# A change to a kernel

A Trainium2 kernel in raw Bass. Each change is traced through the code before it is run; then its result is given, and at the end why.

## The inputs

From the reference program:

~~~python
kernel_name = 'mk_sandwich_d1_jaxref_r8_84cd4a'
~~~

The reference program's inputs, by name, type and shape:

~~~text
L0_attn_x: float32 [8, 512, 128]
L0_attn_norm_g: float32 [128]
L0_attn_norm_b: float32 [128]
L0_attn_Wq: float32 [128, 1024]
L0_attn_Wkv: float32 [128, 2048]
L0_attn_q_scale: float32 [64]
L0_attn_k_scale: float32 [64]
L0_attn_null_kv: float32 [16, 4, 64]
L0_attn_Wout: float32 [1024, 128]
L0_ffn_weight: float32 [128, 128]
L0_ffn_bias: float32 [128]
~~~

## The kernel

This version passes the check below. Parts that the changes do not touch are left out, as marked.

~~~python
from contextlib import ExitStack
import concourse.bass as bass
from concourse import mybir
F32 = mybir.dt.float32
F32R = mybir.dt.float32r
ALU = mybir.AluOpType
ACT = mybir.ActivationFunctionType
AX = mybir.AxisListType
B, N, DIM = 8, 512, 128
H, DH, NNULL = 16, 64, 2
PAIRS = H // 2
TT = N // 128
KT = (N + NNULL + 127) // 128
KCOLS = KT * 128
# ... lines 15 to 18 left out
KEYS = N + NNULL
BOUND = 64.0
DIST = 384 + N + NNULL
EPS = 1e-5
Q0 = [max(0, 128 * kt - NNULL) for kt in range(KT)]
QN = [N - q for q in Q0]
PCOL = [sum(QN[:kt]) for kt in range(KT)]
PW = sum(QN)
CHUNKS = [(0,), (1,), (2, 3, 4)]
NC = len(CHUNKS)
CW = [sum(QN[kt] for kt in c) for c in CHUNKS]
# ... lines 30 to 36 stand in the diff
    if first:
        uses = [("wd", 0) if k[0] == "xd" else k for k in uses if k[0] not in ("y", "f")]
# ... lines 39 to 62 stand in the diff
    def __init__(self, b, first=False, last=False):
        self.b, self.first, self.last = b, first, last
        self.uses = bank_uses(first, last)
        if first:
            self.start, self.before = [len(u) for u in USES_PRO], USES_PRO
        else:
            self.start = [(b - 1) * len(loop) + (len(pro) + len(one)) for pro, one, loop in
                          zip(USES_PRO, bank_uses(True, False), bank_uses(False, False))]
            self.before = bank_uses(False, False)
        self.shift = PAIRS
    def _at(self, bank, key):
        if key in self.uses[bank]:
            return self.start[bank] + self.uses[bank].index(key)
        before = self.before[bank]
        return self.start[bank] - (len(before) - before.index((key[0], key[1] + self.shift)))
# ... lines 78 to 87 stand in the diff
        return slot(table, u, self.first, self.last)
    def ahead(self, v):
        return v < PAIRS or not self.last
    def behind(self, v):
        return v >= 0 or not self.first
    def pair(self, v):
        return self.b * PAIRS + v
class Prologue(Body):
# ... lines 96 to 101 stand in the diff
        self.b, self.first, self.last = B - 1, False, True
        self.uses, self.before, self.shift = USES_TAIL, last.uses, 0
        self.start = [s + len(u) for s, u in zip(last.start, last.uses)]
def every_batch(eng, prologue, body, tail):
    prologue(Prologue())
    body(Body(0, first=True))
    with eng.Fori(1, B - 1) as b:
        body(Body(b))
    body(Body(B - 1, last=True))
    tail(Tail())
def wait_apart(eng, sem, value, carrier):
    eng.wait_ge(sem, value)
    if not isinstance(value, int):
        eng.sem_inc(carrier, 1)
DVE_STEPS_PRO, DVE_STEPS_FIRST, DVE_STEPS_LOOP = 20, 30, 58
def layer(nc, ins, out):
# ... lines 118 to 120 left out
    with ExitStack() as ctx:
        def sb(name, shape, dt=F32):
            return ctx.enter_context(nc.sbuf_tensor(name, shape, dt))
# ... lines 124 to 133 left out
        w_q, w_k, w_v = (split(n, [128, H * DH]) for n in ("w_q", "w_k", "w_v"))
# ... lines 135 to 142 left out
        x_in = sb("x_in", [128, TT, DIM])
        x1 = sb("x1", [128, TT, DIM])
        stats, mv = sb("stats", [128, TT, 6]), sb("mv", [128, TT, 2])
        var, lnv, rstd = sb("var", [128, TT]), sb("lnv", [128, TT]), sb("rstd", [128, TT])
        fstats, fmv = sb("fstats", [128, TT, 6]), sb("fmv", [128, TT, 2])
        fvar, flnv, frstd = sb("fvar", [128, TT]), sb("flnv", [128, TT]), sb("frstd", [128, TT])
        xln, xn = sb("xln", [128, TT, DIM]), sb("xn", [128, TT, DIM])
        xlnT = split("xlnT", [128, KCOLS])
        xnT = split("xnT", [128, N])
        k_hi, k_lo = split("k", [128, PAIRS, KEYS])
        q_hi, q_lo = [[sb(f"q_{part}{s}", [128, N], F32R) for s in range(2)] for part in ("hi", "lo")]
        k_rows = sb("k_rows", [128, PAIRS * KEYS], F32R)
        q_rows = [sb(f"q_rows{s}", [128, N], F32R) for s in range(2)]
# ... lines 156 to 163 stand in the diff
        w_in = heads[:, 0:6, :].rearrange("p (w a) n -> p w (a n)", w=3)
        y_sb, u_sb, tmp = (sb(n, [128, TT, DIM]) for n in ("y_sb", "u_sb", "tmp"))
        amax, scl, rscl = sb("amax", [128, TT * 4]), sb("scl", [128, TT * 4]), sb("rscl", [128, TT * 4])
        g_x, g_s, g_h, g_y = (sb(n, [128, N]) for n in ("g_x", "g_s", "g_h", "g_y"))
        scale_rows, large = sb("scale_rows", [1, 2 * DH]), sb("large", [1, 1])
        is_large = sb("is_large", [1, 1], mybir.dt.int32)
        def flat(t):
# ... lines 171 to 174 left out
        ps_work = psum("ps_work", [128, 3, 512])
        consts_in, late_in = sem("consts_in"), sem("late_in")
        weights_in = [sem(f"weights_in{i}") for i in range(3)]
# ... lines 178 to 180 left out
        w_high, w_low = sem("w_high"), sem("w_low")
        work_filled = [sem(f"work_filled{i}") for i in range(3)]
        work_evacuated = [sem(f"work_evacuated{i}") for i in range(3)]
        x_high = [sem(f"x_high{k}") for k in range(2)]
        xn_split = sem("xn_split")
        squared, reduced, ss_ln, rooted = sem("squared"), sem("reduced"), sem("ss_ln"), sem("rooted")
# ... lines 187 to 201 left out
        qk_scaled = sem("qk_scaled")
# ... lines 203 to 230 left out
        HALF = [slice(0, DH), slice(DH, 128)]
        BIAS = [slice(0, PAD + 1), slice(DH, DH + PAD + 1)]
        block = ctx.enter_context(nc.Block())
        @block.sync
        def _(sp):
            x_t = x.rearrange("b (t p) d -> b p t d", p=128)
            out_t = out.rearrange("b (t p) d -> b p t d", p=128)
            def one(t, b):
                return t[bass.ds(b, 1)].rearrange("b p t d -> p (b t) d")
            for i, t in enumerate((q_scale, k_scale)):
                sp.dma_start(scale_rows[:, DH * i:DH * i + DH], t.rearrange("(a n) -> a n", a=1)).then_inc(scales_in, 16)
            sp.dma_start(x_in[:], one(x_t, 0)).then_inc(x_loaded, 16)
            sp.dma_start(w_in[:, 0, :], wq).then_inc(weights_in[0], 16)
            sp.dma_start(w_in[:, 1, :], wkv[:, 0:1024]).then_inc(weights_in[1], 16)
            sp.dma_start(ident[:], c_ident).then_inc(consts_in, 16)
            sp.dma_start(ones2[:], c_ones2).then_inc(consts_in, 16)
            sp.dma_start(g_sb[:], norm_g.rearrange("(p a) -> p a", a=1)).then_inc(consts_in, 16)
            sp.dma_start(b_sb[:], norm_b.rearrange("(p a) -> p a", a=1)).then_inc(consts_in, 16)
            for rows in HALF:
                sp.dma_start(qs_sb[rows, :], q_scale.rearrange("(p a) -> p a", a=1)).then_inc(consts_in, 16)
                sp.dma_start(ks_sb[rows, :], k_scale.rearrange("(p a) -> p a", a=1)).then_inc(consts_in, 16)
            sp.dma_start(w_in[:, 2, :], wkv[:, 1024:2048]).then_inc(weights_in[2], 16)
            sp.dma_start(key_bias[:], c_bias).then_inc(late_in, 16)
            sp.dma_start(wf_sb[:], weight).then_inc(late_in, 16)
            sp.dma_start(bias_sb[:], bias.partition_broadcast(128)).then_inc(late_in, 16)
            null4 = null_kv.rearrange("(u a) (n c) d -> c n u a d", a=2, c=2)
            sp.wait_ge(cleared, 1)
            sp.dma_start(null_v[0:NNULL, :], null4[1].rearrange("n u a d -> n (u a) d")).then_inc(late_in, 16)
            sp.dma_start(wout_sb[:], wout.rearrange("(u p) n -> p u n", p=128)).then_inc(wout_in, 16)
            def search():
                nulls = null_kv.rearrange("h c (d a) -> h c d a", a=1)
                sp.dma_start(s_dist, c_dist).then_inc(s_dist_in, 16)
                def one_pair(b, u, i):
                    sp.dma_start(s_x[:], one(x_t, b)).then_inc(s_loaded, 16)
                    sp.dma_start(s_wq, wq[:, bass.ds(u * 128, 128)]).then_inc(s_loaded, 16)
                    sp.dma_start(s_wk, wkv[:, bass.ds(u * 128, 128)]).then_inc(s_loaded, 16)
                    for half in range(2):
                        for n in range(NNULL):
                            src = nulls[bass.ds(u * 2 + half, 1), 2 * n].rearrange("h d a -> (h d) a")
                            sp.dma_start(s_k[HALF[half], n:n + 1], src, allow_slow_non_contiguous=True) \
                                .then_inc(s_loaded, 16)
                    sp.dma_start(s_slopes, c_slopes[bass.ds(u * 2, 2)].partition_broadcast(128)).then_inc(s_loaded, 16)
                    sp.wait_ge(s_maxima, i + 1)
                    for half in range(2):
                        sp.dma_start(maxima[bass.ds(i, 1), half].rearrange("a (t p) -> p (a t)", p=128),
                                     s_neg[:, TT * half:TT * half + TT], allow_slow_non_contiguous=True).then_inc(s_stored, 16)
                each_pair(sp, one_pair)
                sp.wait_ge(s_stored, S_ROUNDS * 32)
            if_large(sp, search)
            def store(b):
                sp.dma_start(one(out_t, b), out_sb[:].rearrange("p (t d) -> p t d", d=DIM)).then_inc(out_stored, 16)
            def load_x1(b):
                sp.dma_start(x1[:], one(x_t, b)).then_inc(x1_loaded, 16)
            def prologue(c):
                load_x1(0)
            def body(c):
                if not c.last:
                    sp.wait_ge(normed, c.b * 2 + 1)
                    sp.dma_start(x_in[:], one(x_t, c.b + 1)).then_inc(x_loaded, 16)
                if not c.first:
                    sp.wait_ge(out_ready, c.b)
                    store(c.b - 1)
                    load_x1(c.b)
            def tail(c):
                sp.wait_ge(out_ready, B)
# ... lines 296 to 299 left out
        def _(pool):
# ... lines 301 to 314 left out
            def mask(c, u, j):
                for half in range(2):
# ... lines 317 to 321 left out
                    for kt in CHUNKS[j]:
                        if kt > 0:
                            width = min(128, QN[kt])
                            tk = p[:, PCOL[kt]:PCOL[kt] + width]
                            last = pool.affine_select(out=tk, in_=tk, compare_op=ALU.is_ge, fill=0.0,
# ... lines 327 to 338 left out
            def add_rest(c, u):
                for half in range(2):
                    p, a = probs[u % 2][half], added[u % 2][half]
                    pool.wait_ge(masked, c.pair(u) * 2 + half + 1)
                    for kt in range(2, KT):
                        at = Q0[kt] - Q0[1]
# ... lines 345 to 351 left out
            def set_rows(c, v):
                if not isinstance(c, Prologue):
                    wait_apart(pool, scored, (c.pair(v) - 1) * 2 * NC, pool_waited)
                with pool.If(large_flag > 0):
                    for half in range(2):
                        row = DH * half + MAX_ROW
                        pool.dma_start(q_rows[v % 2][row:row + 1, :], maxima[bass.ds(c.pair(v), 1), half]).then_inc(max_in, 16)
                    wait_apart(pool, max_in, c.pair(v) * 32 + 32, pool_waited)
# ... lines 360 to 377 left out
        def _(act):
            act.preload_act_table_set("natural_log_exp_and_others")
            def search():
                def one_pair(b, u, i):
                    for k in range(2):
# ... lines 383 to 385 left out
                        act.activation(rstd[:], lnv[:], ACT.Exp, scale=-0.5).then_inc(s_rstd, 1)
                    act.wait_ge(s_summed, i + 1)
                    act.activation(s_qr, ps_work[:, 2, :], ACT.Ln)
                    act.activation(s_kr[:, NNULL:NNULL + N], ps_heads[:], ACT.Ln)
                    act.activation(s_kr[:, 0:NNULL], ps_work[:, 0, 0:NNULL], ACT.Ln).then_inc(s_ln, 1)
                    act.wait_ge(s_ln, i * 3 + 3)
                    act.activation(s_qr, s_qr, ACT.Exp, scale=-0.5)
                    act.activation(s_kr, s_kr, ACT.Exp, scale=-0.5).then_inc(s_roots, 1)
                each_pair(act, one_pair)
            if_large(act, search)
            def exps(c, u, j):
                p0, v = PCOL[CHUNKS[j][0]], u % PAIRS
                for half in range(2):
                    k = (u * NC + j) * 2 + half
                    act.wait_ge(scored, c.b * (PAIRS * 2 * NC) + k + 1)
                    if j == 0 and half == 0 and c.behind(u - 2):
# ... lines 402 to 416 stand in the diff
                act.activation(r_s[:], ps_work[:, TURN, :], ACT.Ln).then_inc(work_evacuated[TURN], 1)
                act.wait_ge(work_evacuated[TURN], n + 1)
                act.activation(r_s[:], r_s[:], ACT.Exp, scale=-1.0).then_inc(root_ready, 1)
            def high_q(c, v):
                act.wait_ge(work_filled[TURN], c.n("qT", v) + 1)
                if not isinstance(c, Prologue):
                    act.wait_ge(scored, (c.pair(v) - 1) * 2 * NC)
                act.activation(q_hi[v % 2][:], ps_work[:, TURN, :], ACT.Copy, scale=qk_scale[:, 0:1]).then_inc(q_high, 1)
            def high_k(c, v):
                act.wait_ge(work_filled[TURN], c.n("kT", v) + 1)
                act.activation(k_hi[:, v % PAIRS, NNULL:NNULL + N], ps_work[:, TURN, :], ACT.Copy).then_inc(k_high, 1)
            def rstd_of(ready, k, v, ln, ln_done, dst, done):
# ... lines 429 to 431 left out
                act.activation(dst[:], ln[:], ACT.Exp, scale=-0.5).then_inc(done, 1)
            def high_x(c, k):
                n, bank = c.w("xT", k)
                act.wait_ge(work_filled[bank], n + 1)
                if k == 0:
                    act.activation(xlnT[0][:, NNULL:NNULL + N], ps_work[:, bank, :], ACT.Copy).then_inc(x_high[0], 1)
                else:
                    act.activation(xnT_f, ps_work[:, bank, :], ACT.Identity, bias=b_sb[:, 0:1], scale=g_sb[:, 0:1]) \
                        .then_inc(work_evacuated[bank], 1)
                    act.wait_ge(work_evacuated[bank], n + 1)
                    act.activation(xnT[0][:], xnT_f, ACT.Copy).then_inc(x_high[1], 1)
            def evacuate_work(c, uses):
                for what, t in uses:
                    if what == "xT":
                        high_x(c, t)
                    if what in ("v0", "v1") and t > 0:
                        n, bank = c.w(what, t)
                        cols = slice(0, 512) if what == "v0" else slice(512, 1024)
                        act.wait_ge(work_filled[bank], n + 1)
                        act.activation(v_sb[:, t, cols], ps_work[:, bank, :], ACT.Copy).then_inc(work_evacuated[bank], 1)
            def split_weights(k, parts):
                act.wait_ge(weights_in[k], 16)
                act.activation(parts[0][:], w_in[:, k, :], ACT.Copy).then_inc(w_high, 1)
            def prologue(c):
                rstd_of(var_ready, 0, var, lnv, var_ln, rstd, rstd_ready)
                rstd_of(var_ready, 1, var, lnv, var_ln, rstd, rstd_ready)
                split_weights(0, w_q)
                split_weights(1, w_k)
                act.wait_ge(work_evacuated[1], c.w("null", 0)[0] + 1)
                act.activation(null_r[:], null_sq[:], ACT.Ln).then_inc(null_ln, 1)
                act.wait_ge(null_ln, 1)
                act.activation(null_r[:], null_r[:], ACT.Exp, scale=-0.5).then_inc(null_r_ready, 1)
                act.wait_ge(cleared, 2)
# ... lines 465 to 477 stand in the diff
                for u in STEPS:
                    if c.behind(u - 1):
# ... lines 480 to 502 stand in the diff
                for k in range(3):
                    rstd_of(fvar_ready, (B - 1) * 3 + k, fvar, flnv, fvar_ln, frstd, frstd_ready)
            every_batch(act, prologue, body, tail)
        @block.tensor
        def _(pe):
            def search():
                def one_pair(b, u, i):
                    pe.wait_ge(s_turn, i + 1)
                    for k, src in enumerate((xln, xn)):
                        for t in range(TT):
                            mm = pe.transpose(ps_work[:, k, 128 * t:128 * t + 128], src[:, t, :], ident[:])
                    mm.then_inc(s_turned, 1)
                    pe.wait_ge(s_features, i + 1)
                    pe.matmul(ps_work[:, 0, :], s_wq, s_xnT, start=True, stop=True)
                    pe.matmul(ps_work[:, 1, :], s_wk, s_xT, start=True, stop=True).then_inc(s_projected, 1)
# ... lines 518 to 520 left out
                    pe.matmul(ps_work[:, 0, 0:NNULL], ones2[:], s_kr[:, 0:NNULL], start=True, stop=True).then_inc(s_summed, 1)
                    pe.wait_ge(s_operands, i + 1)
                    for half in range(2):
                        for t in range(TT):
                            n = half * TT + t
                            if n > 1:
                                pe.wait_ge(s_read, i * 2 * TT + n - 1)
                            q = s_q[HALF[half], 128 * t:128 * t + 128]
                            at = 2 * (n % 2)
# ... lines 530 to 535 left out
            def use_work(c, *key):
                n, bank = c.w(*key)
                if not (isinstance(n, int) and n < 1):
                    pe.wait_ge(work_evacuated[bank], n)
                return ps_work[:, bank, :]
            def filled(c, *key):
                return work_filled[c.w(*key)[1]]
            def product(out_, a, b_):
# ... lines 544 to 573 stand in the diff
                    at_keys = u * KEYS + 128 * kt
                    end = min(128 * kt + 128, KEYS)
                    tiles = [k_hi[:, u, 128 * kt:end], k_lo[:, u, 128 * kt:end],
                             k_hi[:, u, 128 * kt:end], k_rows[:, at_keys:at_keys + end - 128 * kt]]
                    parts = list(zip(tiles, (q_hi, q_hi, q_lo, q_rows), (HALF, HALF, HALF, BIAS)))
                    for n, (kk, qq, rows) in enumerate(parts):
                        for half in range(2):
                            o = ps_scores[0:end - 128 * kt, (k + half) % 4, at:at + QN[kt]]
                            mm = pe.matmul(o, kk[rows[half], :], qq[u % 2][rows[half], Q0[kt]:],
                                           start=(n == 0), stop=(n == len(parts) - 1))
                            if kt == CHUNKS[j][-1] and n == len(parts) - 1:
                                mm.then_inc(scored, 1)
                    at += QN[kt]
            def weigh(c, u):
# ... lines 588 to 591 left out
                for kt in range(KT):
                    for half in range(2):
                        h0 = DH * (2 * (u % PAIRS) + half)
                        mm = pe.matmul(ps_heads[HALF[half], Q0[kt]:], v_sb[:, kt, h0:h0 + DH],
                                       probs[u % 2][half][:, PCOL[kt]:PCOL[kt] + QN[kt]],
                                       start=(kt == 0), stop=(kt == KT - 1))
                mm.then_inc(weighted, 1)
            def sums(c, u):
                o = use_work(c, "sum", u)
                pe.wait_ge(summed, c.pair(u) * 2 + 2)
                for half in range(2):
                    pe.matmul(o[HALF[half], 0:Q0[1]], ones[:], probs[u % 2][half][:, 0:Q0[1]], start=True, stop=True)
                for half in range(2):
                    mm = pe.matmul(o[HALF[half], Q0[1]:], ones[:], added[u % 2][half][:], start=True, stop=True)
                mm.then_inc(work_filled[TURN], 1)
            def value_tile(c, half, t):
                o = use_work(c, f"v{half}", t)
                product(o, [p[:, 128 * t:128 * t + 128] for p in xlnT],
                        [w[:, 512 * half:512 * half + 512] for w in w_v]).then_inc(filled(c, f"v{half}", t), 1)
            def transposes(o, src, done):
                for t in range(TT):
                    mm = pe.transpose(o[:, 128 * t:128 * t + 128], src(t), ident[:])
                mm.then_inc(done, 1)
            def turn_x(c, b, k):
                src = (xln, xn)[k]
# ... lines 617 to 620 left out
            def add_out(o, t, pairs):
                for v in pairs:
                    mm = pe.matmul(o, heads[:, v, 128 * t:128 * t + 128], wout_sb[:, v, :],
                                   start=(v == 0), stop=(v == PAIRS - 1))
                return mm
            def project_out(c, k):
                pe.wait_ge(headed, c.pair(0))
                o = use_work(c, "y", k)
                for i in range(2):
                    mm = add_out(o[:, 128 * i:128 * i + 128], 2 * k + i, range(PAIRS))
                mm.then_inc(filled(c, "y", k), 1)
# ... lines 632 to 634 left out
            def linear(c):
                o = use_work(c, "f", 0)
                pe.wait_ge(work_evacuated[0], c.w("xd", 0)[0] + 1)
                for t in range(TT):
                    mm = pe.matmul(o[:, 128 * t:128 * t + 128], xdT[:, 128 * t:128 * t + 128], wdT[:],
                                   start=True, stop=True)
                mm.then_inc(filled(c, "f", 0), 1)
            def prologue(c):
                pe.wait_ge(consts_in, 16 * N_CONST)
                o = use_work(c, "null", 0)
                pe.wait_ge(null_ready, 1)
                pe.matmul(o[:, 0:PAIRS * NNULL], ones2[:], null_sq[:].rearrange("p u n -> p (u n)"),
# ... lines 647 to 659 stand in the diff
                pe.wait_ge(late_in, 16 * N_LATE)
            def fill(c, uses):
                for what, t in uses:
                    if what == "v0":
                        value_tile(c, 0, t)
                    if what == "v1":
                        value_tile(c, 1, t)
                    if what == "y":
                        project_out(c, t)
                    if what == "xd":
                        turn_xd(c, c.b - 1)
                    if what == "wd":
                        pe.wait_ge(wd_ready, 1)
                        pe.transpose(use_work(c, "wd", 0)[:, 0:128], wd_sb, ident[:]).then_inc(work_filled[0], 1)
                    if what == "f":
                        linear(c)
                    if what == "xT":
                        turn_x(c, c.b + 1, t)
            def body(c):
# ... lines 679 to 699 stand in the diff
                pe.wait_ge(headed, c.pair(PAIRS - 2))
                for t in range(TT):
                    add_out(ps_scores[:, t, 0:DIM], t, range(PAIRS - 2))
                weigh(c, PAIRS - 1)
                sums(c, PAIRS - 1)
                pe.wait_ge(headed, c.pair(PAIRS - 1))
                for t in range(TT):
                    add_out(ps_scores[:, t, 0:DIM], t, [PAIRS - 2])
                pe.wait_ge(headed, c.pair(PAIRS))
                for t in range(TT):
                    mm = add_out(ps_scores[:, t, 0:DIM], t, [PAIRS - 1])
                mm.then_inc(y_summed, 1)
# ... lines 712 to 715 left out
        def _(dve):
            own = Steps(dve, step, dve_waited)
            stepped, settle = own.stepped, own.settle
            def fetch(c, *key):
                n, bank = c.w(*key)
                dve.wait_ge(work_filled[bank], n + 1)
                return ps_work[:, bank, :]
            dve.wait_ge(scales_in, 32)
            dve.tensor_tensor(scale_rows[:, 0:DH], scale_rows[:, 0:DH], scale_rows[:, DH:2 * DH], ALU.mult).then_inc(found, 1)
            dve.wait_ge(found, 1)
            dve.tensor_reduce(large[:], scale_rows[:, 0:DH], AX.X, ALU.max, apply_absolute_value=True).then_inc(found, 1)
            dve.wait_ge(found, 2)
            dve.tensor_scalar(is_large[:], large[:], BOUND / SCALE, None, ALU.is_gt).then_inc(large_found, 1)
            def search():
# ... lines 730 to 733 left out
                def one_pair(b, u, i):
# ... lines 735 to 764 left out
                    for half in range(2):
                        for t in range(TT):
                            n = half * TT + t
                            dve.wait_ge(s_scored, i * 2 * TT + n + 1)
                            at = 2 * (n % 2)
# ... lines 770 to 779 left out
                dve.tensor_tensor(qk_scale[:], qs_sb[:], ks_sb[:], ALU.mult).then_inc(found, 1)
                dve.wait_ge(found, 3)
                dve.tensor_scalar(qk_scale[:], qk_scale[:], SCALE, None, ALU.mult).then_inc(found, 1)
# ... lines 783 to 795 left out
            def standardise(dst, src, agg, r):
                for t in range(TT):
                    last = dve.tensor_scalar(dst[:, t, :], src[:, t, :], agg[:, t, 0:1], r[:, t:t + 1],
# ... lines 799 to 811 left out
            def evacuate_x(c, k):
                mid = slice(NNULL, NNULL + N)
                if k == 0:
                    src = fetch(c, "xT", 0)
                    dve.wait_ge(x_high[0], c.b + 2)
                    dve.tensor_tensor(xlnT[1][:, mid], src, xlnT[0][:, mid], ALU.subtract).then_inc(evacuated(c, "xT", k), 1)
                else:
                    dve.wait_ge(x_high[1], c.b + 2)
                    dve.tensor_tensor(xnT[1][:], xnT_f, xnT[0][:], ALU.subtract).then_inc(xn_split, 1)
            def evacuate_v(c, half, t):
                cols = slice(512 * half, 512 * half + 512)
                src = fetch(c, f"v{half}", t)
                if t == 0:
                    ins_ = dve.tensor_tensor(v_sb[:, 0, cols], src, null_v[:, cols], ALU.add)
# ... lines 826 to 844 stand in the diff
                src = fetch(c, "kT", v)
                dve.wait_ge(k_high, c.pair(v) + 1)
                dve.tensor_tensor(k_lo[:, u, mid], src, k_hi[:, u, mid], ALU.subtract).then_inc(work_evacuated[TURN], 1)
            def split_q(c, v):
                s = v % 2
                src = fetch(c, "qT", v)
                dve.wait_ge(q_high, c.pair(v) + 1)
                dve.scalar_tensor_tensor(q_lo[s][:], src, qk_scale[:, 0:1], q_hi[s][:],
                                         ALU.mult, ALU.subtract).then_inc(work_evacuated[TURN], 1)
            def finish_heads(c, u):
                dve.wait_ge(root_ready, c.pair(u) + 1)
                dve.wait_ge(weighted, c.pair(u) + 1)
                dve.tensor_tensor(heads[:, u % PAIRS, :], ps_heads[:, :], r_s[:], ALU.mult).then_inc(headed, 1)
# ... lines 858 to 898 left out
            def finish_y(c, k):
                src = fetch(c, "y", k)
                dve.tensor_copy(flat(y_sb)[:, 256 * k:256 * k + 256], src[:, 0:256]).then_inc(evacuated(c, "y", k), 1)
                if k == 1:
                    for i in range(2):
                        n, bank = c.w("y", i)
# ... lines 905 to 921 left out
            def finish_f(c):
                n, bank = c.w("f", 0)
                dve.tensor_tensor(y_sb[:], fetch(c, "f", 0).rearrange("p (t d) -> p t d", d=DIM),
                                  bias_sb[:].rearrange("p (a d) -> p a d", a=1).to_broadcast([128, TT, DIM]),
                                  ALU.add).then_inc(work_evacuated[bank], 1)
                dve.wait_ge(work_evacuated[bank], n + 1)
# ... lines 928 to 933 left out
            def evacuate(c, uses, shared=False):
                for what, t in uses:
# ... lines 936 to 939 left out
                    if what == "xd":
                        dve.tensor_copy(xdT, fetch(c, "xd", 0)).then_inc(evacuated(c, "xd", 0), 1)
                    if what == "wd":
                        dve.tensor_copy(wdT[:], fetch(c, "wd", 0)[:, 0:128]).then_inc(evacuated(c, "wd", 0), 1)
                    if what == "f":
                        finish_f(c)
                    if what == "xT":
                        evacuate_x(c, t)
            def low_weights(k, parts):
                dve.wait_ge(w_high, k + 1)
                dve.tensor_tensor(parts[1][:], w_in[:, k, :], parts[0][:], ALU.subtract).then_inc(w_low, 1)
            def prologue(c):
                own.start(0)
                prep_stats(0)
                prep_xln(0)
                prep_xn(0)
                dve.wait_ge(null_in, 64)
                dve.tensor_tensor(null_sq[:], null_k[:], null_k[:], ALU.mult).then_inc(null_ready, 1)
                low_weights(0, w_q)
                src = fetch(c, "null", 0)[:, 0:PAIRS * NNULL]
                dve.tensor_copy(null_sq[:].rearrange("p u n -> p (u n)"), src).then_inc(work_evacuated[1], 1)
                dve.wait_ge(cleared, 2)
                dve.wait_ge(consts_in, 16 * N_CONST)
                evacuate_x(c, 0)
                evacuate_x(c, 1)
                low_weights(1, w_k)
                stepped(dve.tensor_tensor(qk_scale[:], qs_sb[:], ks_sb[:], ALU.mult))
                settle()
                dve.tensor_scalar(qk_scale[:], qk_scale[:], SCALE, None, ALU.mult).then_inc(qk_scaled, 1)
                dve.wait_ge(null_r_ready, 1)
                stepped(dve.scalar_tensor_tensor(null_sq[:], null_r[:], 1e12, null_k[:], ALU.min, ALU.mult))
                settle()
# ... lines 972 to 989 stand in the diff
                for u in STEPS:
                    if c.behind(u - 2):
# ... lines 992 to 1003 stand in the diff
                        if u == 2:
                            prep_xln(c.b + 1)
                    if c.first:
                        if u == 4:
                            quantise_scale(wf_sb[:], 128)
                        if u == 5:
                            quantise_round(128)
                    if not c.first:
# ... lines 1012 to 1117 left out
~~~

## The check

Each version is built for the chip and then run in the instruction-level simulator with its race detector on. The run must end, and the outputs must be finite and agree with the reference within bounds. A version can fail by a data race, a semaphore race, a deadlock, NaN or inf, wrong values, a read of memory that it has not written, or a refusal by the build. The simulator fills memory that was never written with NaN and refuses most reads of bytes that still belong to an earlier tile.

## Change 1, to the kernel above

~~~diff
--- before.py
+++ after.py
@@ -30,7 +30,7 @@
 STEPS = range(PAIRS)
 MIDDLE = {0: [("v0", 2)], 1: [("y", 0)], 2: [("v1", 0)], 3: [("v1", 2)], 4: [("v1", 4)], 5: [("xT", 1)], 6: [("xd", 0)],
           7: [("v0", 0)]}
-LATE = {0: [("v0", 3)], 1: [("y", 1)], 2: [("v1", 1)], 3: [("v1", 3)], 5: [("xT", 0)], 6: [("f", 0)], 7: [("v0", 1)]}
+LATE = {0: [("v0", 3)], 1: [("y", 1)], 2: [("v1", 1)], 3: [("v1", 3)], 4: [("xT", 0)], 6: [("f", 0)], 7: [("v0", 1)]}
 END = {0: [("v0", 4)]}
 def slot(table, u, first, last):
     uses = table.get(u, [])
@@ -39,24 +39,27 @@
     if last:
         uses = [k for k in uses if k[0] != "xT" and not (k[0] == "v0" and u == 7)]
     return uses
+def group_of(u):
+    return ("q", u + 2) if u % 2 == 0 else ("k", u + 3)
+def step_of(what, v):
+    return v - v % 2 - (2 if what == "q" else 3)
 def bank_uses(first, last):
     a, b, c = [], [], []
     for u in STEPS:
         if u + 1 < PAIRS or not last:
             c += [("qT", u + 1)]
+        if group_of(u)[1] < PAIRS or not last:
+            a += [("tok", u)]
         if u + 2 < PAIRS or not last:
-            a += [("q", u + 2)]
-            b += [("k", u + 2)]
-        if u + 1 < PAIRS or not last:
-            c += [("kT", u + 1)]
+            c += [("kT", u + 2)]
         a += slot(MIDDLE, u, first, last)
         b += slot(LATE, u, first, last) + slot(END, u, first, last)
         if u > 0 or not first:
             c += [("sum", u - 1)]
     return [a, b, c]
-USES_PRO = [[("xT", 1), ("q", PAIRS), ("q", PAIRS + 1)],
-            [("null", 0), ("xT", 0), ("k", PAIRS), ("k", PAIRS + 1)],
-            [("v0", 0), ("qT", PAIRS), ("kT", PAIRS), ("v0", 1)]]
+USES_PRO = [[("xT", 1), ("tok", 5), ("tok", 6), ("tok", 7)],
+            [("null", 0), ("xT", 0)],
+            [("kT", PAIRS), ("kT", PAIRS + 1), ("qT", PAIRS), ("v0", 0), ("v0", 1)]]
 USES_TAIL = [[("xd", 0)], [("f", 0)], [("sum", PAIRS - 1)]]
 TURN = 2
 class Body:
@@ -78,10 +81,11 @@
     def w(self, *key):
         bank = next(i for i, uses in enumerate(self.uses) if key in uses)
         return self._at(bank, key), bank
-    def q(self, v):
-        return self._at(0, ("q", v))
-    def k(self, v):
-        return self._at(1, ("k", v))
+    def tok(self, u):
+        return self._at(0, ("tok", u))
+    def late(self, u):
+        uses = [slot(LATE, s, self.first, self.last) + slot(END, s, self.first, self.last) for s in range(u)]
+        return self.start[1] + sum(len(x) for x in uses)
     def n(self, *key):
         return self._at(TURN, key)
     def place(self, table, u):
@@ -96,6 +100,8 @@
     def __init__(self):
         self.b, self.first, self.last = -1, False, False
         self.uses, self.start = USES_PRO, [0] * 3
+    def late(self, u):
+        return len(USES_PRO[1])
 class Tail(Body):
     def __init__(self):
         last = Body(B - 1, last=True)
@@ -156,8 +162,8 @@
         v_sb = sb("v_sb", [128, KT, H * DH])
         r_s = sb("r_s", [128, N])
         sq = sb("sq", [128, 2, N])
-        ss, ln_ss, r_qk = sb("ss", [128, 4 * TT]), sb("ln_ss", [128, 4 * TT]), sb("r_qk", [128, 4 * TT])
-        qn, kn = [[sb(f"{name}{s}", [128, N]) for s in range(2)] for name in ("qn", "kn")]
+        ss, ln_ss, r_tok = sb("ss", [128, 4 * TT]), sb("ln_ss", [128, 4 * TT]), sb("r_tok", [128, 4 * TT])
+        qn, kn = [sb(name, [128, TT, 256]) for name in ("qn", "kn")]
         probs = [[sb(f"probs{s}{h}", [128, PW]) for h in range(2)] for s in range(2)]
         added = [[sb(f"added{s}{h}", [128, QN[1]]) for h in range(2)] for s in range(2)]
         heads = sb("heads", [128, PAIRS, N])
@@ -402,15 +408,14 @@
                         act.wait_ge(work_filled[TURN], c.n("sum", u - 2) + 1)
                     act.activation(probs[v % 2][half][:, p0:p0 + CW[j]], ps_scores[:, k % 4, 0:CW[j]], ACT.Exp,
                                    bias=key_bias[:, 2 * v + half:2 * v + half + 1]).then_inc(exped, 1)
-            def squares(c, v):
-                act.wait_ge(work_filled[0], c.q(v) + 1)
-                act.wait_ge(work_filled[1], c.k(v) + 1)
+            def squares(c, u):
+                act.wait_ge(work_filled[0], c.tok(u) + 1)
                 act.activation(sq[:], ps_work[:, 0:2, :], ACT.Square).then_inc(squared, 1)
-            def roots(c, v):
-                act.wait_ge(reduced, c.pair(v) + 1)
+            def roots(c, u):
+                act.wait_ge(reduced, c.pair(u) + 4)
                 act.activation(ln_ss[:], ss[:], ACT.Ln).then_inc(ss_ln, 1)
-                act.wait_ge(ss_ln, c.pair(v) + 1)
-                act.activation(r_qk[:], ln_ss[:], ACT.Exp, scale=-0.5).then_inc(rooted, 1)
+                act.wait_ge(ss_ln, c.pair(u) + 4)
+                act.activation(r_tok[:], ln_ss[:], ACT.Exp, scale=-0.5).then_inc(rooted, 1)
             def root_sum(c, v):
                 n = c.n("sum", v)
                 act.wait_ge(work_filled[TURN], n + 1)
@@ -465,13 +470,17 @@
                 act.wait_ge(consts_in, 16 * N_CONST)
                 high_x(c, 0)
                 high_x(c, 1)
+                squares(c, 5)
+                roots(c, 5)
+                high_k(c, PAIRS)
+                squares(c, 6)
+                roots(c, 6)
+                high_k(c, PAIRS + 1)
                 split_weights(2, w_v)
-                for v in (PAIRS, PAIRS + 1):
-                    squares(c, v)
-                    roots(c, v)
+                squares(c, 7)
+                roots(c, 7)
                 act.wait_ge(qk_scaled, 1)
                 high_q(c, PAIRS)
-                high_k(c, PAIRS)
                 act.wait_ge(late_in, 16 * N_LATE)
                 evacuate_work(c, [("v0", 1)])
             def body(c):
@@ -480,23 +489,23 @@
                         exps(c, u - 1, 2)
                     if c.ahead(u + 1):
                         high_q(c, u + 1)
+                    if c.ahead(group_of(u)[1]):
+                        squares(c, u)
+                    exps(c, u, 0)
+                    if c.ahead(group_of(u)[1]):
+                        roots(c, u)
                     if c.ahead(u + 2):
-                        squares(c, u + 2)
-                    exps(c, u, 0)
-                    if c.ahead(u + 2):
-                        roots(c, u + 2)
-                    if c.ahead(u + 1):
-                        high_k(c, u + 1)
+                        high_k(c, u + 2)
                     exps(c, u, 1)
+                    if c.behind(u - 1):
+                        root_sum(c, u - 1)
                     evacuate_work(c, c.place(MIDDLE, u))
                     if u in (1, 2) and not c.last:
                         rstd_of(var_ready, (c.b + 1) * 2 + u - 1, var, lnv, var_ln, rstd, rstd_ready)
                     if u in (2, 3, 7) and not c.first:
                         rstd_of(fvar_ready, (c.b - 1) * 3 + (2, 3, 7).index(u), fvar, flnv, fvar_ln, frstd, frstd_ready)
-                    if u == 5 and not c.last:
+                    if u == 4 and not c.last:
                         evacuate_work(c, c.place(LATE, u))
-                    if c.behind(u - 1):
-                        root_sum(c, u - 1)
             def tail(c):
                 exps(c, PAIRS - 1, 2)
                 root_sum(c, PAIRS - 1)
@@ -544,30 +553,29 @@
                 pe.matmul(out_, a[0], b_[0], start=True, stop=False)
                 pe.matmul(out_, a[0], b_[1], start=False, stop=False)
                 return pe.matmul(out_, a[1], b_[0], start=False, stop=True)
-            def project(c, v):
-                cols = slice(128 * (v % PAIRS), 128 * (v % PAIRS) + 128)
-                for what, weights, src, lead in (("q", w_q, xnT, 0), ("k", w_k, xlnT, NNULL)):
-                    o = use_work(c, what, v)
-                    if isinstance(c, Prologue):
-                        pe.wait_ge(w_low, 1 if what == "q" else 2)
-                    for t in range(TT):
-                        at = lead + 128 * t
-                        mm = product(o[:, 128 * t:128 * t + 128], [x_[:, at:at + 128] for x_ in src],
-                                     [w[:, cols] for w in weights])
-                    mm.then_inc(filled(c, what, v), 1)
+            def project(c, u):
+                what, v = group_of(u)
+                weights, src, lead = (w_q, xnT, 0) if what == "q" else (w_k, xlnT, NNULL)
+                cols = slice(128 * (v % PAIRS), 128 * (v % PAIRS) + 256)
+                if isinstance(c, Prologue) and u < 7:
+                    pe.wait_ge(w_low, 1 if what == "k" else 2)
+                use_work(c, "tok", u)
+                pe.wait_ge(work_evacuated[1], c.late(u))
+                for t in range(TT):
+                    at = lead + 128 * t
+                    o = ps_work[:, t // 2, 256 * (t % 2):256 * (t % 2) + 256]
+                    mm = product(o, [x_[:, at:at + 128] for x_ in src], [w[:, cols] for w in weights])
+                mm.then_inc(work_filled[0], 1)
             def turn(c, what, v):
-                src = (qn if what == "qT" else kn)[v % 2]
-                if what == "qT":
-                    pe.wait_ge(work_evacuated[0], c.q(v) + 1)
-                else:
-                    pe.wait_ge(work_evacuated[1], c.k(v) + 1)
-                transposes(use_work(c, what, v), lambda t: src[:, 128 * t:128 * t + 128], work_filled[TURN])
+                src, col = (qn if what == "qT" else kn), 128 * (v % 2)
+                pe.wait_ge(work_evacuated[0], c.tok(step_of(what[0], v)) + 1)
+                transposes(use_work(c, what, v), lambda t: src[:, t, col:col + 128], work_filled[TURN])
             def scores(c, u, j):
                 k = (u * NC + j) * 2
                 if not (c.first and k < 4):
                     pe.wait_ge(exped, c.b * (PAIRS * 2 * NC) + k - 2)
                 if j == 0:
-                    pe.wait_ge(work_evacuated[TURN], c.n("kT", u) + 1)
+                    pe.wait_ge(work_evacuated[TURN], c.n("qT", u) + 1)
                     pe.wait_ge(rows_set, c.pair(u) + 1)
                 at = 0
                 for kt in CHUNKS[j]:
@@ -647,13 +655,15 @@
                           start=True, stop=True).then_inc(work_filled[1], 1)
                 turn_x(c, 0, 0)
                 turn_x(c, 0, 1)
+                project(c, 5)
+                turn(c, "kT", PAIRS)
                 x_turned(c)
-                project(c, PAIRS)
+                project(c, 6)
+                turn(c, "kT", PAIRS + 1)
+                project(c, 7)
+                turn(c, "qT", PAIRS)
                 pe.wait_ge(w_low, 3)
                 value_tile(c, 0, 0)
-                project(c, PAIRS + 1)
-                turn(c, "qT", PAIRS)
-                turn(c, "kT", PAIRS)
                 value_tile(c, 0, 1)
                 pe.wait_ge(rows_in, 16 * N_ROWS)
                 pe.wait_ge(wout_in, 16)
@@ -679,21 +689,22 @@
                 for u in STEPS:
                     if c.ahead(u + 1):
                         turn(c, "qT", u + 1)
-                    if c.ahead(u + 2):
-                        if u + 2 == PAIRS:
+                    if c.ahead(group_of(u)[1]):
+                        if u == 6:
                             x_turned(c)
-                        project(c, u + 2)
+                        project(c, u)
                     scores(c, u, 0)
                     scores(c, u, 1)
-                    if c.ahead(u + 1):
-                        turn(c, "kT", u + 1)
+                    if c.ahead(u + 2):
+                        turn(c, "kT", u + 2)
                     if c.behind(u - 1):
                         weigh(c, u - 1)
+                        sums(c, u - 1)
                     fill(c, c.place(MIDDLE, u))
+                    if c.ahead(group_of(u)[1]):
+                        pe.wait_ge(work_evacuated[0], c.tok(u) + 1)
                     fill(c, c.place(LATE, u))
                     fill(c, c.place(END, u))
-                    if c.behind(u - 1):
-                        sums(c, u - 1)
                     scores(c, u, 2)
             def tail(c):
                 pe.wait_ge(exped, B * PAIRS * 2 * NC)
@@ -826,19 +837,20 @@
                 else:
                     ins_ = dve.tensor_copy(v_sb[:, t, cols], src)
                 ins_.then_inc(evacuated(c, f"v{half}", t), 1)
-            def reduce_squares(c, v):
-                dve.wait_ge(squared, c.pair(v) + 1)
+            def reduce_squares(c, u):
+                dve.wait_ge(squared, c.pair(u) + 4)
                 dve.tensor_reduce(ss[:], sq[:].rearrange("p w (g d) -> p (w g) d", d=DH), AX.X, ALU.add).then_inc(reduced, 1)
-            def normalise(c, what, v):
-                bank, dst, r = (0, qn, r_qk[:, 0:2 * TT]) if what == "q" else (1, kn, r_qk[:, 2 * TT:4 * TT])
-                src = fetch(c, what, v)
-                dve.wait_ge(rooted, c.pair(v) + 1)
-                if not isinstance(c, Prologue):
-                    dve.wait_ge(work_filled[TURN], c.n(what + "T", v - 2) + 1)
-                dve.scalar_tensor_tensor(dst[v % 2][:].rearrange("p (g d) -> p g d", d=DH),
-                                         r.rearrange("p (g d) -> p g d", d=1).to_broadcast([128, 2 * TT, DH]), 1e12,
-                                         src.rearrange("p (g d) -> p g d", d=DH), ALU.min, ALU.mult) \
-                    .then_inc(work_evacuated[bank], 1)
+            def normalise(c, u):
+                what, v = group_of(u)
+                fetch(c, "tok", u)
+                dve.wait_ge(rooted, c.pair(u) + 4)
+                if u == 7 or not isinstance(c, Prologue):
+                    dve.wait_ge(work_filled[TURN], c.n(what + "T", v - 1) + 1)
+                dst = qn if what == "q" else kn
+                dve.scalar_tensor_tensor(dst[:].rearrange("p t (g d) -> p (t g) d", d=DH),
+                                         r_tok[:].rearrange("p (g d) -> p g d", d=1).to_broadcast([128, 4 * TT, DH]), 1e12,
+                                         ps_work[:, 0:2, :].rearrange("p w (g d) -> p (w g) d", d=DH), ALU.min, ALU.mult) \
+                    .then_inc(work_evacuated[0], 1)
             def split_k(c, v):
                 u = v % PAIRS
                 mid = slice(NNULL, NNULL + N)
@@ -972,18 +984,19 @@
                 stepped(dve.tensor_copy(k_hi[:, :, 0:NNULL], null_sq[:]))
                 settle()
                 stepped(dve.tensor_tensor(k_lo[:, :, 0:NNULL], null_sq[:], k_hi[:, :, 0:NNULL], ALU.subtract))
+                reduce_squares(c, 5)
+                normalise(c, 5)
+                split_k(c, PAIRS)
+                reduce_squares(c, 6)
+                normalise(c, 6)
+                split_k(c, PAIRS + 1)
                 low_weights(2, w_v)
-                reduce_squares(c, PAIRS)
-                normalise(c, "q", PAIRS)
-                normalise(c, "k", PAIRS)
+                reduce_squares(c, 7)
+                normalise(c, 7)
+                dve.wait_ge(qk_scaled, 1)
+                split_q(c, PAIRS)
                 dve.wait_ge(late_in, 16 * N_LATE)
                 evacuate_v(c, 0, 0)
-                reduce_squares(c, PAIRS + 1)
-                normalise(c, "q", PAIRS + 1)
-                normalise(c, "k", PAIRS + 1)
-                dve.wait_ge(qk_scaled, 1)
-                split_q(c, PAIRS)
-                split_k(c, PAIRS)
                 own.check(DVE_STEPS_PRO)
             def body(c):
                 own.start(DVE_STEPS_PRO if c.first else (c.b - 1) * DVE_STEPS_LOOP + (DVE_STEPS_PRO + DVE_STEPS_FIRST))
@@ -992,12 +1005,11 @@
                         finish_heads(c, u - 2)
                     if c.ahead(u + 1):
                         split_q(c, u + 1)
+                    if c.ahead(group_of(u)[1]):
+                        reduce_squares(c, u)
+                        normalise(c, u)
                     if c.ahead(u + 2):
-                        reduce_squares(c, u + 2)
-                        normalise(c, "q", u + 2)
-                        normalise(c, "k", u + 2)
-                    if c.ahead(u + 1):
-                        split_k(c, u + 1)
+                        split_k(c, u + 2)
                     if not c.last:
                         if u == 1:
                             prep_stats(c.b + 1)
~~~

### Trace

1. The diff, hunk by hunk.
 - Tables: `LATE` moves `("xT", 0)` from step 5 to step 4.
 - `group_of`, `step_of`, `bank_uses`, `USES_PRO`: the separate uses for q and k become one token group per step, q or k of two pairs, holding banks 0 and 1 and counted on bank 0 as `tok`. `kT` moves to `u + 2`.
 - `Body.tok`, `late`, and `Prologue.late`: new counts for `work_filled[0]`, `work_evacuated[0]` and `work_evacuated[1]`.
 - Buffers: `r_qk` becomes `r_tok`. `qn` and `kn` become one `[128, TT, 256]` tile each.
 - ACT: `squares`, `roots`, the prologue order, the body order, and `root_sum` earlier.
 - PE: `project`, `turn`, the `scores` wait, and the prologue and body order. `sums` moves before `fill`.
 - DVE: `reduce_squares`, `normalise`, and the prologue and body order.

2. Groups. `group_of` gives u=0: q2, 1: k4, 2: q4, 3: k6, 4: q6, 5: k8, 6: q8, 7: k10. Each covers two pairs, `cols` of width 256 from `128 * (v % PAIRS)`; the largest start is 768, so it ends at 1024, inside the weights. In the prologue u=5, 6, 7 make k0/k1, q0/q1, k2/k3 of batch 0. `step_of("k", 2)` and `step_of("k", 3)` are both -1, and `_at` maps `("tok", -1)` to `("tok", 7)`, which is in both `before` lists. `step_of("q", 1)` = -2 maps to tok 6. `step_of("k", 9)` = 5. Each turn waits for the group that holds its pair.

3. Counts of `squared`, `reduced`, `rooted`. In the prologue `pair(5) + 4` = -8+5+4 = 1, then 2 and 3. Batch 0, u=0 gives 4; u=7 gives 11; batch 1, u=0 gives 12. The last batch skips only u=5..7, at the end. The counts match.

4. Reuse of `kn` and `qn`. Does `normalise(1)` overwrite `kn` before kT3 is turned? It waits on `c.n(what + "T", v - 1) + 1` with v=4, so kT3. PE turns kT3 at step 1, after the scores and before it waits for tok 1's evacuation in that step. There is no cycle, since DVE's `split_q(2)` precedes and frees the turn bank. At u=0, v-1=1 and qT1 is turned first on PE. At u=7, v-1=9 and kT9 is turned in the same step. In the prologue only u=7 reuses a tile, and it waits for kT9 (index 1, value 2). This is ordered.

5. Banks 0 and 1. `project` writes `ps_work[:, t // 2, ...]`, 256 fp32 per product, two products per bank. Within a bank, each product's group ends before the next starts, and the second product's start clears only has_written bits, not data, by the Trainium skill's PSUM page. Is bank 1 free? `pe.wait_ge(work_evacuated[1], c.late(u))` counts the LATE and END uses of earlier steps. In the prologue it is 2, for null and xT 0. Before LATE refills bank 1, PE waits `work_evacuated[0] >= c.tok(u) + 1`, which comes from `normalise`, the last reader of both banks; the squares reads come before it through `squared`, `reduced`, `rooted`. This closes.

6. Turn bank. Uses per step are qT u+1, kT u+2, sum u-1, and PE now issues the turns and then `sums` in that order. ACT's `high_q`, `high_k`, `root_sum` and DVE's splits follow it. `scores` needs kT u (filled at step u-2) and qT u (step u-1, later), so waiting for qT u covers both because each use waits for the previous evacuation. At batch 0, qT 0 maps to ("qT", 8), index 2 of 5: the wait is 3, and kT8, kT9, qT8 are the first three uses.

7. New x at step 4. `xlnT` is rewritten after turn_x at LATE 4. Its last old readers are project(3) and `("v1", 4)` in MIDDLE 3, both earlier on PE. project(5) waits for bank 1's count, which includes xT 0 and therefore the DVE write of `xlnT[1]`. project(6) follows `x_turned` and the MIDDLE 5 turn of xT 1. This is sound as far as printed.

8. Weights in the prologue. The new line is `pe.wait_ge(w_low, 1 if what == "k" else 2)` for u < 7. Who increments `w_low`? DVE runs `low_weights(0, w_q)` first and `low_weights(1, w_k)` later, each `.then_inc(w_low, 1)`. So value 1 means `w_q[1]` is written, and value 2 means `w_k[1]` is written. The removed line had 1 for q and 2 for k.
 The first group is project(5) = ("k", 8), with weights `w_k` and cols 0:256. It waits only for `w_low >= 1`. `product` then runs `pe.matmul(out_, a[0], b_[1], ...)`, reading `w_k[1]`.

9. Does another wait cover it? `use_work(c, "tok", 5)` waits for `work_evacuated[0] >= 1`. That increment comes from ACT's Identity activation in `high_x(c, 1)`, which follows ACT's `split_weights(1, w_k)`, so `w_k[0]` is behind it. It does not involve DVE's write of `w_k[1]`. `work_evacuated[1] >= 2` is met by the null copy and `evacuate_x(c, 0)`. On DVE the order is:
   `evacuate_x(c, 0)`
   `evacuate_x(c, 1)`
   `low_weights(1, w_k)`
 The last increment PE waits for therefore precedes the write of `w_k[1]` by two instructions. The earlier `turn_x` calls need xln and xn, which DVE prepared at the start; their left-out lines cannot reasonably depend on `low_weights(1)`, which stands after `evacuate_x`, a consumer of those same turns. `x_turned(c)` comes after project(5). Nothing printed orders the PE read after the DVE write.

10. Timing. After `evacuate_x(c, 0)` DVE still waits for `x_high[1]`, subtracts 512 columns, then subtracts 1024 columns for `w_k[1]`. By the Trainium skill's VectorE page fp32 tensor_tensor takes about a nanosecond per element, so this write lands over a microsecond after PE is released. The read and the write of `w_k[1]` are unordered, and PE is likely to read before the write. Bytes never written would be NaN there, and could be reported as E or G, but the fault itself is a missing order between two engines.

11. project(6) (q) waits for 2, stronger than needed. project(7) (k) has no `w_low` wait but runs after project(6)'s wait for 2 on the same queue. Only project(5) is exposed.

12. Weighing. The counts, bank ownership, turn-tile reuse and moved transposes close. The swapped threshold for `w_low` leaves PE's first k projection reading `w_k[1]` with no order against the DVE instruction that writes it, on every schedule and in the prologue, before anything else can fail. The race detector is expected to flag that pair first; NaN from the unwritten bytes is the lesser alternative.

Verdict before the run: it fails with a data race (chance of passing: 3 in 100).

### Result

The version read memory that it had not written, or went out of bounds.

~~~text
RuntimeError: Attempt to read data for sbuf tensor w_k_lo (id: 13) accessed memory that's uninitialized
~~~

## Trying a fix

Steps 8 and 9 found this fault: `w_k_lo` in the message is the tile read as `b_[1]` in `project(c, 5)`, let through at `w_low` 1. The first projection must wait for count 2; only the threshold line is wrong.

~~~diff
--- before.py
+++ after.py
@@ -559,5 +559,5 @@
                 cols = slice(128 * (v % PAIRS), 128 * (v % PAIRS) + 256)
                 if isinstance(c, Prologue) and u < 7:
-                    pe.wait_ge(w_low, 1 if what == "k" else 2)
+                    pe.wait_ge(w_low, 2)
                 use_work(c, "tok", u)
                 pe.wait_ge(work_evacuated[1], c.late(u))
~~~

Count 2 comes from `low_weights(1, w_k)`, so both halves of `w_q` and `w_k` are ready before groups 5 and 6. No cycle appears: DVE reaches that write after the two `turn_x` calls, which PE issues earlier, and ACT has split `w_k` before `high_x`. The third increment follows `normalise(c, 6)`, hence both waits. The remaining risk is a later count in the batches that the early stop hid. Chance of passing: 85 in 100.

The patched version passed the check.

The pass confirms that count 2 of `w_low` closes the refused read; the patched version was not run on a chip. The patch cures the fault. Group 6 gets no new order: its wait was 2 already. "must wait for count 2" holds only while DVE writes `w_q` first; with the thresholds of change 1, swapping the two `low_weights` calls for `w_q` and `w_k` on DVE is another place to mend, untried here, since `low_weights(1, w_k)` waits for both splits through `w_high`. The body of `split` is left out; that `w_k[1]` is `w_k_lo` is read from the order in `k_hi, k_lo = split(...)` and from the name in the message. Given up is any overlap of `project(c, 5)` with `evacuate_x(c, 1)` and the `w_k` subtraction.

## Why change 1 failed

The deciding rule comes from the code's semaphore counts: a count names a write only by the order in which the producer makes its increments. Before the change, the q projection came first and waited for the first increment, that of `w_q`; the k projection waited for the second, that of `w_k`.

The order is missing on a chip too: engines synchronise only through semaphores by the Trainium skill's architecture page, so PE could multiply by whatever stale bytes lie there.

The trace in hindsight. Steps 8 and 9 found the real cause, and the patched version's pass agrees. Steps 10 and 12 chose the wrong kind. Step 12 says "The race detector is expected to flag that pair first; NaN from the unwritten bytes is the lesser alternative", and step 10 lists E or G only in passing.

The assumption left unchecked was which check meets the fault first. Step 10 had already worked out that PE is released while DVE still waits for `x_high[1]` and has two subtractions to do, so the read is likely to come before the write. No earlier writer of `w_k[1]` is printed, and the stated check refuses a read of memory not yet written. The read thus meets unwritten bytes before any conflicting write exists to form a pair.

Step 12's "on every schedule" fits the missing order; that the read comes first rests on timing.

Step 7 also misplaces a use: it puts `("v1", 4)` in MIDDLE 3, but the table has it in `MIDDLE` step 4, which PE still issues before `LATE` step 4, so its conclusion is unchanged.

To carry over. When a change alters which operand is consumed first, check that each semaphore threshold is at least the count that the producer reaches by writing that operand. If the first write of a matmul operand in SBUF comes after the released read, forecast an uninitialized read rather than a race.
